# A change to a kernel

A Trainium2 kernel in raw Bass. Each change is traced through the code before it is run; then its result is given, and at the end why.

## The inputs

From the reference program:

~~~python
kernel_name = 'mk_seq_preln_d1_jaxref_r4_332231'
_drawn_inputs = setup_inputs
def setup_inputs(seed: int=0):
    np.random.seed(seed)
    _w = jnp.asarray
    def _L0_attn_setup():
        import jax, jax.numpy as jnp
        import numpy as np
        B, S, QD = (2, 1024, 512)
        H, D = (32, 64)
        INNER = H * D
        key = jax.random.key(seed)
        ks = jax.random.split(key, 6)
        scale = 1.0 / np.sqrt(QD)
        return {'hidden_states': jax.random.normal(ks[0], (B, S, QD), dtype=jnp.float32), 'Wq': jax.random.normal(ks[1], (QD, INNER), dtype=jnp.float32) * scale, 'Wk': jax.random.normal(ks[2], (QD, INNER), dtype=jnp.float32) * scale, 'Wv': jax.random.normal(ks[3], (QD, INNER), dtype=jnp.float32) * scale, 'Wo': jax.random.normal(ks[4], (INNER, QD), dtype=jnp.float32) * (1.0 / np.sqrt(INNER)), 'bo': jax.random.normal(ks[5], (QD,), dtype=jnp.float32) * 0.01}
    _L0_attn_in = _L0_attn_setup()
    def _L0_ffn_setup():
        import jax, jax.numpy as jnp
        import numpy as np
        E, TOP_K, D, H = (8, 2, 512, 352)
        B, S = (2, 512)
        key = jax.random.key(seed)
        ks = jax.random.split(key, 8)
        x = jax.random.normal(ks[0], (B, S, D), dtype=jnp.float32)
        gate_w = jax.random.normal(ks[1], (E, D), dtype=jnp.float32) * (1.0 / np.sqrt(D))
        gate_b = jax.random.normal(ks[2], (E,), dtype=jnp.float32) * 0.01
        bias = jnp.zeros((E,), dtype=jnp.float32)
        w1 = jax.random.normal(ks[3], (E, H, D), dtype=jnp.float32) * (1.0 / np.sqrt(D))
        b1 = jax.random.normal(ks[4], (E, H), dtype=jnp.float32) * 0.01
        w2 = jax.random.normal(ks[5], (E, D, H), dtype=jnp.float32) * (1.0 / np.sqrt(H))
        b2 = jax.random.normal(ks[6], (E, D), dtype=jnp.float32) * 0.01
        return {'x': x, 'gate_w': gate_w, 'gate_b': gate_b, 'bias': bias, 'w1': w1, 'b1': b1, 'w2': w2, 'b2': b2}
    _L0_ffn_in = _L0_ffn_setup()
    _d = {'L0_attn_hidden_states': _L0_attn_in['hidden_states'], 'L0_attn_Wq': _L0_attn_in['Wq'], 'L0_attn_Wk': _L0_attn_in['Wk'], 'L0_attn_Wv': _L0_attn_in['Wv'], 'L0_attn_Wo': _L0_attn_in['Wo'], 'L0_attn_bo': _L0_attn_in['bo'], 'L0_ffn_gate_w': _L0_ffn_in['gate_w'], 'L0_ffn_gate_b': _L0_ffn_in['gate_b'], 'L0_ffn_bias': _L0_ffn_in['bias'], 'L0_ffn_w1': _L0_ffn_in['w1'], 'L0_ffn_b1': _L0_ffn_in['b1'], 'L0_ffn_w2': _L0_ffn_in['w2'], 'L0_ffn_b2': _L0_ffn_in['b2']}
    _x0 = _d['L0_attn_hidden_states']
    _d['L0_attn_hidden_states'] = jax.random.normal(jax.random.fold_in(jax.random.key(seed), 1), (1, 2048, 512), dtype=_x0.dtype)
    del _x0
    return _d
def setup_inputs(seed=0):
    import zlib
    import numpy as np
    out = dict(_drawn_inputs(seed))
    spreads = {'L0_ffn_bias': (0.0, 0.1)}
    factors = {'L0_ffn_b1': 8.0, 'L0_ffn_b2': 8.0}
    for name, (base, spread) in spreads.items():
        noise = np.random.default_rng([zlib.crc32(name.encode()), seed]).standard_normal(out[name].shape)
        drawn = base * np.exp(spread * noise) if base else spread * noise
        out[name] = jnp.asarray(drawn.astype(out[name].dtype))
    for name, factor in factors.items():
        out[name] = (out[name] * factor).astype(out[name].dtype)
    return out
~~~

## The kernel

This version passes the check below. Parts that the changes do not touch are left out, as marked.

~~~python
from contextlib import ExitStack
import concourse.bass as bass
from concourse import mybir
F32 = mybir.dt.float32
F32R = mybir.dt.float32r
# ... lines 6 to 11 stand in the diff
AX_X = mybir.AxisListType.X
ds = bass.ds
P = 128
T = 2048
D = 512
INNER = 2048
HD = 64
NT = T // P
FB = D // P
CW = 512
NC = INNER // CW
# ... lines 23 to 25 left out
E = 8
H = 352
EH = E * H
HB = 3
HR = H - 2 * P
W1T = EH // P
NS = T * 2 // P + E - 1
TW = NS + 1
EROWS = T // P + 1
MROWS = E * EROWS + 1
FAR = 1e30
EPS = 1e-5
KB = 1024
# ... lines 39 to 49 stand in the diff
    xn = sb("xn", NT * D, 64 * KB)
# ... lines 51 to 59 left out
    at = sb("at", FB * CW, 168 * KB)
# ... lines 61 to 81 left out
    x_in = sb("x_in", D, 170 * KB)
# ... lines 83 to 89 stand in the diff
    ident = sb("ident", P, M0)
    ones = sb("ones", P, M0 + 512, F32R)
# ... lines 92 to 115 left out
    slot_token = sb("slot_token", TW, M0 + 7072, I32)
    slot_gate = sb("slot_gate", TW, M0 + 7232)
    tile_expert = sb("tile_expert", TW, M0 + 7392, I32)
    b1T = sb("b1T", HB * E, M0 + 7552)
    b2T = sb("b2T", FB * E, M0 + 7712)
    zero = sb("zero", D, 198 * KB)
    w1_hi = sb("w1_hi", FB * EH, 0, F32R)
    w1_lo = sb("w1_lo", FB * EH, 44 * KB, F32R)
    w2_hi = sb("w2_hi", E * HB * D, 88 * KB, F32R)
    w2_lo = sb("w2_lo", E * HB * D, 136 * KB, F32R)
# ... lines 126 to 132 stand in the diff
    meta_in = sb("meta_in", 2 * P, M0 + 3072)
    R2 = 196 * KB
    used = [R2]
    def small_sb(name, cols, dt=F32):
        at_ = used[0]
        used[0] += -(-(2 if dt is BF16 else 4) * cols // 32) * 32
        assert used[0] <= R2 + 4 * KB
        return sb(name, cols, at_, dt)
# ... lines 141 to 147 left out
    before = small_sb("before", P, BF16)
# ... lines 149 to 155 left out
    slot_i = [small_sb(f"slot_i{b}", 2, I32) for b in range(2)]
    vals = [small_sb(f"vals{b}", 4) for b in range(2)]
# ... lines 158 to 165 stand in the diff
    add_iota = sb("add_iota", TW, AT_END + 320, I32)
    n_e = small_sb("n_e", E)
    same2 = sb("same2", 2, AT_END + 480)
    add_after = sb("add_after", NS, M0 + 6656, I32)
    add_last = sb("add_last", 1, M0 + 6976, I32)
    far = sb("far", TW, M0 + 6816)
# ... lines 172 to 184 stand in the diff
        def pb(name, n=1):
            return ctx.enter_context(nc.psum_tensor(name, [P, n * 512], F32))
        def sem(name):
            return ctx.enter_context(nc.semaphore(name))
        pA = pb("pA", 4)
        pK = pb("pK", 2)
        pT = pb("pT", 1)
        pX = pb("pX", 1)
# ... lines 193 to 202 left out
        s_wq = [sem(f"s_wq{i}") for i in range(NC)]
# ... lines 204 to 227 left out
        wk_lo_ready = sem("wk_lo_ready")
# ... lines 229 to 251 left out
        q_put = sem("q_put")
# ... lines 253 to 259 left out
        xb_ready = sem("xb_ready")
# ... lines 261 to 267 stand in the diff
        score_put = sem("score_put")
        score_ready = sem("score_ready")
        dump_stored = sem("dump_stored")
# ... lines 271 to 280 left out
        w_put = sem("w_put")
        w_hi_ready = sem("w_hi_ready")
        w_lo_ready = sem("w_lo_ready")
# ... lines 284 to 298 left out
        experts_ready = sem("experts_ready")
        after_ready = sem("after_ready")
        meta_put = sem("meta_put")
        ids_ready = sem("ids_ready")
        far_ready = sem("far_ready")
# ... lines 304 to 312 stand in the diff
        h_ready = sem("h_ready")
        hT_put = sem("hT_put")
        hT_ready = sem("hT_ready")
        hT_hi_ready = sem("hT_hi_ready")
        hT_lo_ready = sem("hT_lo_ready")
# ... lines 318 to 320 left out
        WSTEPS = W1T + E * HB
        w_bank = lambda k: (pK, pK, pA, pA, pA, pA)[k % 6][:, (0, 1, 0, 1, 2, 3)[k % 6] * 512:((0, 1, 0, 1, 2, 3)[k % 6] + 1) * 512]
        PE_STEPS = [*range(4), 11, 15, 19, 22, 25, 31, 37]
        W1_SUBS = sum(k < W1T for k in PE_STEPS)
        DVE_STEPS = [k for k in range(WSTEPS) if k not in PE_STEPS]
# ... lines 326 to 341 left out
        by8 = lambda a: a.rearrange("p (n e) -> p n e", e=E)
        tiles_of, up_to, spare, past = (small[:, i * E:(i + 1) * E] for i in range(4))
        blocks = lambda a: a[:, :].rearrange("p (f n) -> p f n", f=FB)
        gw_bank = (pA[:, 0:512], pA[:, 512:1024], gw_late[:, 2 * D:3 * D])
# ... lines 346 to 356 stand in the diff
                sp.dma_start(wk_in[:, :].rearrange("p (f n) -> p f n", f=FB),
                             Wk[:, c * CW:(c + 1) * CW].rearrange("(f p) n -> p f n", p=P)).then_inc(s_wk, 16)
# ... lines 359 to 368 left out
            sp.dma_start(bo_b[:, :], bo.partition_broadcast(P)).then_inc(s_small, 16)
            sp.dma_start(gb_b[:, :], gate_b.partition_broadcast(P)).then_inc(s_small, 16)
            sp.dma_start(gb2_b[:, :], gbias.partition_broadcast(P)).then_inc(s_small, 16)
            for c in range(1, NC):
                sp.wait_ge(wk_lo_ready, c * FB)
                load_wk(c)
            def load_wq(c):
                sp.dma_start(wk_in[:, :].rearrange("p (f n) -> p f n", f=FB),
                             Wq[:, c * CW:(c + 1) * CW].rearrange("(f p) n -> p f n", p=P)).then_inc(s_wq[c], 16)
            def load_pair(n, b):
                sp.dma_start(wv_in[:, b * D:(b + 1) * D].rearrange("p (f n) -> p f n", f=FB),
                             Wv[:, ds(n * P, P)].rearrange("(f p) n -> p f n", p=P)).then_inc(s_wv[b], 16)
                sp.dma_start(wo_in[:, b * D:(b + 1) * D], Wo[ds(n * P, P), :]).then_inc(s_wv[b], 16)
            load_pair(0, 0)
            load_pair(1, 1)
            sp.wait_ge(wk_lo_ready, NC * FB)
            load_wq(0)
            sp.wait_ge(xnT_ready, NT)
            for g in range(4):
                sp.dma_start(xnT_dram[4 * g:4 * g + 4].rearrange("t p n -> p t n"),
                             xnT[:, 4 * g * D:4 * (g + 1) * D].rearrange("p (t n) -> p t n", t=4)
                             ).then_inc(xnT_stored, 16)
            with sp.Fori(1, NP // 2 - 2) as h:
                for b in range(2):
                    sp.wait_ge(m_put, 2 * h + (b - 1))
# ... lines 394 to 416 left out
            sp.dma_start(meta_rows[0:P, :], meta_src[:, :]).then_inc(meta_filled, 16)
# ... lines 418 to 424 stand in the diff
            def next_xnT(t):
                sp.wait_ge(xnT_hi_ready, t + (NC * NT + 2))
                sp.wait_ge(xnT_lo_ready, t + (NC * NT + 2))
                if not isinstance(t, int) or t + 2 < NT:
                    sp.dma_start(xnT_in[:, :], xnT_dram[ds(t + 2, 1)].rearrange("a p n -> (a p) n")).then_inc(s_xnTin, 16)
# ... lines 430 to 435 left out
            def tile_io(t):
                if not (isinstance(t, int) and t == 1):
                    next_xnT(t)
                sp.wait_ge(x2_ready, t)
# ... lines 440 to 447 stand in the diff
            load_w1(0, 4, s_w1a)
# ... lines 449 to 456 left out
            sp.wait_ge(q_put, NC * NT - 3)
            load_w1(6, 10, s_w1b)
            sp.wait_ge(q_put, NC * NT - 2)
# ... lines 460 to 467 stand in the diff
            load_w1(15, 16, s_w1c)
            load_w2(0)
            load_w2(1)
            sp.wait_ge(dots_done, E * (NT - 2))
            load_w1(17, W1T, s_w1c)
            sp.wait_ge(o_put, NC * NT)
            load_w1(16, 17, s_w1c)
            sp.wait_ge(x2_ready, NT)
# ... lines 476 to 498 stand in the diff
            pool.wait_ge(pool_own, 1)
            pool.affine_select(ident[:, :], ident[:, :], pattern=[[-1, P]], base=0, channel_multiplier=1,
# ... lines 501 to 506 left out
            def link(ins):
                linked[0] += 1
                ins.then_inc(pool_link, 1)
                pool.wait_ge(pool_link, linked[0])
            pool.memset(kacc[:, :], 0.0).then_inc(consts_ready, 1)
            def pool_operands(n):
                b = slice(n % 2 * D, (n % 2 + 1) * D)
                pool.wait_ge(operands_hi, n + 1)
                pool.tensor_tensor(wv_lo[:, b], wv_in[:, b], f(wv_hi[:, b]), ALU.subtract).then_inc(wv_lo_ready, 1)
# ... lines 516 to 524 left out
            pool.memset(zero[:, :], 0.0).then_inc(zero_ready, 1)
# ... lines 526 to 546 left out
            link(pool.affine_select(tri8[:, :].rearrange("p (a b) -> p a b", a=E), tri8[:, :].rearrange("p (a b) -> p a b", a=E),
                                    pattern=[[1, E], [-1, E]], base=0, channel_multiplier=0,
# ... lines 549 to 555 stand in the diff
            pool.wait_ge(meta_filled, 32)
            STEPS = 8
            pair2 = lambda a: a[:, :].rearrange("p (c e) -> p c e", c=2)
            over2 = lambda a: a[:, :].unsqueeze(1).to_broadcast([P, 2, E])
            def step(r, i, ins):
# ... lines 561 to 577 left out
            def put_slots(r, b):
# ... lines 579 to 581 left out
                step(r, 4, pool.tensor_tensor(pair2(prod), pair2(hot[b]), over2(slot8[b]), ALU.mult))
                step(r, 5, pool.tensor_tensor(pair2(prod)[:, :, 0:4], pair2(prod)[:, :, 0:4], pair2(prod)[:, :, 4:8], ALU.add))
# ... lines 584 to 613 stand in the diff
                if i == NS - 1:
                    last = pool.value_load(add_last[0:1, 0:1], min_val=16, max_val=16 * NS)
                    pool.wait_ge(s_add[i % 2], last)
# ... lines 617 to 625 left out
                rows = y_last[:, :] if i == NS - 1 else y[:, i % 2 * D:(i % 2 + 1) * D]
                pool.indirect_dma_start(out, bass.IndirectOffsetOnAxis(slot_token[:, i:i + 1].bitcast(U32), 0),
                                        rows, None, bounds_check=T - 1, oob_is_err=False,
                                        compute_op=ALU.add).then_inc(s_add[i % 2], 16)
            def put_b2(e):
                pool.tensor_copy(w2_in[e][:, :].rearrange("p (f n) -> p f n", f=FB)[:, :, H:H + 1],
                                 b2T[:, e * FB:(e + 1) * FB].unsqueeze(2)).then_inc(b2_put, 1)
# ... lines 633 to 638 stand in the diff
            def tab(ins):
                tabled[0] += 1
                ins.then_inc(table_step, 1)
                pool.wait_ge(table_step, tabled[0])
            def fold(a, n):
                while n > 1:
                    n //= 2
                    tab(pool.tensor_tensor(a[:, :, 0:n], a[:, :, 0:n], a[:, :, n:2 * n], ALU.add))
            pool.wait_ge(x2_ready, NT)
# ... lines 648 to 654 stand in the diff
# ... lines 655 to 665 left out
            pool.indirect_dma_start(meta_in[:, :], None, meta_rows, bass.IndirectOffsetOnAxis(meta_row[:, :].bitcast(U32), 0)
                                    ).then_inc(s_metain, 16)
# ... lines 668 to 686 stand in the diff
            tab(pool.tensor_scalar(padt[:, 0:NS], padt[:, 0:NS], E - 0.5, None, ALU.is_ge))
            tab(pool.tensor_tensor(same[:, 0:NS - 1], same[:, 0:NS - 1], padt[:, 1:NS], ALU.add))
# ... lines 689 to 691 left out
            tab(pool.tensor_tensor(same2[:, 0:1], same2[:, 1:2], padt[:, NS - 1:NS], ALU.add))
            tab(pool.tensor_scalar(same2[:, 1:2], same2[:, 0:1], 1.0, -16.0, ALU.min, ALU.mult))
# ... lines 694 to 703 stand in the diff
            pool.dma_reset()
        @block.scalar
        def _(act):
            def split_wk(c, b):
# ... lines 708 to 712 left out
                nc.scalar.copy(wk_hi[:, at_:at_ + CW], wk_in[:, b * CW:(b + 1) * CW]).then_inc(wk_hi_ready, 1)
# ... lines 714 to 716 left out
            def put_xnT(t):
                act.wait_ge(xnT_put, t + 1)
                nc.scalar.copy(xnT[:, ds(t * D, D)], pT[:, :]).then_inc(xnT_ready, 1)
# ... lines 720 to 965 left out
# ... lines 966 to 971 stand in the diff
                act.wait_ge(w_sub_put, PE_STEPS.index(k) + 1)
                src, rows, dst = w_step(k, w1_lo, w2_lo, w_bank(k))
                nc.scalar.copy(dst, src).then_inc(w_act_ready, 1)
            act.wait_ge(o_put, NC * NT)
# ... lines 976 to 987 left out
            for k in range(6, WSTEPS - 2):
# ... lines 989 to 1038 stand in the diff
                dve.wait_ge(sqrt_ready, n + 1)
                nc.vector.reciprocal(rs[:, 1:2], rs[:, 0:1]).then_inc(rstd_step, 1)
                dve.wait_ge(rstd_step, 4 * n + 1)
                nc.vector.tensor_scalar(rs[:, 2:3], mv[:, 1:2], EPS, rs[:, 1:2], ALU.add, ALU.mult).then_inc(rstd_step, 1)
                dve.wait_ge(rstd_step, 4 * n + 2)
                nc.vector.tensor_scalar(rs[:, 3:4], rs[:, 2:3], rs[:, 1:2], -0.5, ALU.mult, ALU.mult).then_inc(rstd_step, 1)
                dve.wait_ge(rstd_step, 4 * n + 3)
                nc.vector.tensor_scalar(rs[:, 4:5], rs[:, 3:4], 1.5, rs[:, 1:2], ALU.add, ALU.mult).then_inc(rstd_step, 1)
# ... lines 1047 to 1057 left out
            def normalize1(t):
                newton_rstd(t)
                normalize(xn[:, ds(t * D, D)], xn[:, ds(t * D, D)]).then_inc(xn_ready, 1)
            def lo(dst, src, hi):
                return nc.vector.tensor_tensor(dst, src, f(hi), ALU.subtract)
# ... lines 1063 to 1190 left out
            def dve_qsT(m, b):
                dve.wait_ge(qsT_hi_ready, m + 1)
                s = slice(b * CW, (b + 1) * CW)
                lo(qsT_lo[:, s], pA[:, (2 + b) * 512:(3 + b) * 512], qsT_hi[:, s]).then_inc(qsT_lo_ready, 1)
            def dve_qx(t, b):
                dve.wait_ge(xnT_hi_ready, t + (NC * NT + 1))
                s = slice(b * D, (b + 1) * D)
                lo(xnT_lo[:, s], xnT_in[:, :], xnT_hi[:, s]).then_inc(xnT_lo_ready, 1)
            def residual(t):
# ... lines 1200 to 1203 left out
                o = pA[:, 512:1024] if isinstance(t, int) and t == 1 else pX[:, :]
                nc.vector.tensor_tensor(x2[:, :], o, xb[:, :], ALU.add).then_inc(x2_ready, 1)
# ... lines 1206 to 1224 stand in the diff
                    dve.wait_ge(score_put, 1 if t == 0 else 2)
                    s, dots_of = scores_pe[:, :], pT[:, 0:E]
                else:
                    dve.wait_ge(dots_done, E * t)
# ... lines 1229 to 1240 left out
                nc.vector.tensor_copy(topi[:, ds(t * E, E)], topi8[:, :]).then_inc(top_kept, 1)
# ... lines 1242 to 1351 left out
            def w_lo(k):
                dve.wait_ge(w_hi_ready, k + 1)
                src, rows, dst = w_step(k, w1_lo, w2_lo, w_bank(k))
# ... lines 1355 to 1359 left out
            def tiles_per_expert():
# ... lines 1361 to 1368 left out
                v.tensor_tensor(c8, by8(tri8[:, :]), many(tiles_of, E), ALU.mult).then_inc(tiles_step, 1)
# ... lines 1370 to 1379 left out
            v.tensor_copy(slot_token[:, :], pX[:, 0:TW]).then_inc(ids_ready, 1)
            v.tensor_copy(far[:, :], pX[:, TW:2 * TW]).then_inc(far_ready, 1)
            lo_steps(META_AT, WSTEPS - 2)
            def hT_fill():
                dve.wait_ge(w_put, WSTEPS)
                v.memset(hT[96:128, 2 * P:3 * P], 0.0).then_inc(hT_ones, 1)
                dve.wait_ge(hT_ones, 1)
                v.memset(hT[96:97, 2 * P:3 * P], 1.0).then_inc(hT_ones, 1)
# ... lines 1388 to 1433 stand in the diff
        def _(pe):
            def three(dst, lhs, rhs, start, stop):
                nc.tensor.matmul(dst, lhs[0], rhs[0], start=start, stop=False)
                nc.tensor.matmul(dst, lhs[0], rhs[1], start=False, stop=False)
                return nc.tensor.matmul(dst, lhs[1], rhs[0], start=False, stop=stop)
            def two(pair, at, n):
                return (pair[0][:, at:at + n] if isinstance(at, int) else pair[0][:, ds(at, n)],
                        pair[1][:, at:at + n] if isinstance(at, int) else pair[1][:, ds(at, n)])
            pe.wait_ge(ident_ready, 1)
            def transpose_xn(t, b):
# ... lines 1444 to 1446 left out
                for i in range(FB):
                    last = nc.tensor.transpose(pT[:, i * P:(i + 1) * P], xn[:, t * D + i * P:t * D + (i + 1) * P], ident[:, :])
                last.then_inc(xnT_put, 1)
            def project_k(n, c, b):
# ... lines 1451 to 1453 left out
                for i in range(FB):
                    if isinstance(n, int) and n == 0:
                        pe.wait_ge(wk_lo_ready, i + 1)
                    last = three(pK[:, b * 512:(b + 1) * 512], two((xnT_hi, xnT_lo), b * D + i * P, P),
                                 two((wk_hi, wk_lo), c * (FB * CW) + i * CW, CW), i == 0, i == FB - 1)
                last.then_inc(kproj_done, 1)
            def accumulate_at(n, b, start=False, stop=False):
                pe.wait_ge(xn_lo_ready, n + 1)
                pe.wait_ge(k_lo_ready, n + 1)
                for i in range(FB):
                    last = three(pA[:, i * 512:(i + 1) * 512], two((xn_hi, xn_lo), b * D + i * P, P),
# ... lines 1465 to 1533 left out
            def project_q(m, t, c, b):
# ... lines 1535 to 1543 left out
                for i in range(FB):
                    last = three(pK[:, bank * 512:(bank + 1) * 512], two((xnT_hi, xnT_lo), b * D + i * P, P),
# ... lines 1546 to 1555 left out
            def times_m(m, c, b, o):
# ... lines 1557 to 1559 left out
                for j in range(CB):
                    last = three(o, two((qsT_hi, qsT_lo), b * CW + j * P, P),
# ... lines 1562 to 1573 left out
            def transpose_xn2(t):
                pe.wait_ge(xn2_ready, t + 1)
                for i in range(FB):
                    last = nc.tensor.transpose(pT[:, i * P:(i + 1) * P], xn2[:, i * P:(i + 1) * P], ident[:, :])
# ... lines 1578 to 1695 left out
            def subtract_hi(k):
                pe.wait_ge(w_hi_ready, k + 1)
                raw(k, False)
                dst, rows, hi = w_step(k, w1_hi, w2_hi, w_bank(k))
# ... lines 1700 to 1726 left out
            def meta_transpose():
# ... lines 1728 to 1730 left out
                nc.tensor.transpose(pX[:, TW:2 * TW], m[:, :, 1], ident[0:TW, 0:TW]).then_inc(meta_put, 1)
            for k in range(16, WSTEPS - 2):
                w_transpose(k)
                if k - 2 in PE_STEPS:
# ... lines 1735 to 1762 stand in the diff
                if not (isinstance(i, int) and (i == 0 or i >= NS - 2)):
                    pe.wait_ge(y_ready, i)
                for n in range(HB):
# ... lines 1766 to 1768 left out
                    last = three(y_bank(i), hs, (w2_hi[0:w, ds(at_, D)], w2_lo[0:w, ds(at_, D)]),
                                 n == 0, n == HB - 1)
# ... lines 1771 to 1796 stand in the diff
            pe_y(NS - 3, 0, expert(NS - 3))
            pe_hT(NS - 1)
# ... lines 1799 to 1818 left out
~~~

## The check

Each version is built for the chip and then run in the instruction-level simulator with its race detector on. The run must end, and the outputs must be finite and agree with the reference within bounds. A version can fail by a data race, a semaphore race, a deadlock, NaN or inf, wrong values, a read of memory that it has not written, or a refusal by the build. The simulator fills memory that was never written with NaN and refuses most reads of bytes that still belong to an earlier tile.

## Change 1, to the kernel above

~~~diff
--- before.py
+++ after.py
@@ -6,6 +6,7 @@
 BF16 = mybir.dt.bfloat16
 F16 = mybir.dt.float16
 I32 = mybir.dt.int32
+U16 = mybir.dt.uint16
 U32 = mybir.dt.uint32
 ALU = mybir.AluOpType
 ACT = mybir.ActivationFunctionType
@@ -39,11 +40,11 @@
 BASE = 16512
 def block_kernel(nc, x, Wq, Wk, Wv, Wo, bo, gate_w, gate_b, gbias, w1, b1, w2, b2, out):
     xnT_dram = nc.dram_tensor("xnT_dram", (NT, P, D), F32, kind="Internal").ap()
-    xn2_dram = nc.dram_tensor("xn2_dram", (T + P, D), F32, kind="Internal").ap()
+    xr_dram = nc.dram_tensor("xr_dram", (MROWS * P, 2 * D), U16, kind="Internal").ap()
     meta_dram = nc.dram_tensor("meta_dram", (MROWS * P, 2), F32, kind="Internal").ap()
     meta_rows = meta_dram.rearrange("(r p) v -> r (p v)", p=P)
     def sb(name, cols, at, dt=F32, parts=P):
-        assert at + (2 if dt in (BF16, F16) else 4) * cols <= 229344 - BASE, name
+        assert at + (2 if dt in (BF16, F16, U16) else 4) * cols <= 229344 - BASE, name
         return nc.alloc_sbuf_tensor_at(name, [parts, cols], dt, offset=BASE + at)
     wk_hi = sb("wk_hi", FB * INNER, 0, F32R)
     wk_lo = sb("wk_lo", FB * INNER, 32 * KB, F32R)
@@ -83,7 +84,9 @@
     xb = sb("xb", D, 172 * KB)
     x2 = sb("x2", D, 174 * KB)
     xn2 = sb("xn2", D, 176 * KB)
-    gprod = [sb("gprod0", D, 178 * KB), sb("gprod1", D, 201 * KB)]
+    xp = sb("xp", 2 * D, 178 * KB, U16)
+    xp_last = sb("xp_last", 2 * D, 102 * KB, U16)
+    gprod = sb("gprod", D, 201 * KB)
     gw_b = sb("gw_b", 5 * D, 180 * KB)
     gw_late = sb("gw_late", 3 * D, 190 * KB)
     M0 = 200 * KB
@@ -126,7 +129,8 @@
     w1_at = [(n * KB) for n in (152, 154, 156, 158, 190, 192, *range(104, 122, 2), 134, 136, 194, 182, 184, 186, 188)]
     w1_in = [sb(f"w1_in{k}", D, w1_at[k]) for k in range(W1T)]
     W2C = H + 1
-    w2_at = [122 * KB, 122 * KB + 5664, 156 * KB + 5664, 156 * KB, 156 * KB + 2 * 5664, 156 * KB + 3 * 5664,
+    W2M = 156 * KB - 128
+    w2_at = [122 * KB, 122 * KB + 5664, W2M + 5664, W2M, W2M + 2 * 5664, W2M + 3 * 5664,
              184 * KB, 184 * KB + 5664]
     w2_in = [sb(f"w2_in{e}", FB * W2C, w2_at[e]) for e in range(E)]
     meta_src = sb("meta_src", 2 * P, M0 + 1024)
@@ -158,8 +162,8 @@
     iota32 = sb("iota32", P, used[0], I32)
     cmp = small_sb("cmp", TW * E)
     small = small_sb("small", 6 * E)
-    meta_row = small_sb("meta_row", 1, I32)
-    AT_END = 195 * KB + 384
+    meta_row = sb("meta_row", 1, M0 + 8000, I32)
+    AT_END = M0 + 4096
     padt = sb("padt", TW, AT_END)
     add_base = sb("add_base", NS, AT_END + 160)
     same = sb("same", NS, AT_END + 320)
@@ -172,13 +176,11 @@
     gate_e = sb("gate_e", TW, M0 + 7840)
     gT_hi = sb("gT_hi", D, 184 * KB, F32R)
     gT_lo = sb("gT_lo", D, 186 * KB, F32R)
-    g1_hi = sb("g1_hi", D, M0 + 1024, F32R)
-    g1_lo = sb("g1_lo", D, M0 + 3072, F32R)
-    h_in = sb("h_in", H, 188 * KB)
-    hT = sb("hT", HB * P, 188 * KB + 1408)
-    hT_hi = [sb("hT_hi0", HB * P, 190 * KB + 896, F32R), sb("hT_hi1", HB * P, M0 + 5120, F32R)]
-    hT_lo = [sb("hT_lo0", HB * P, 192 * KB + 384, F32R), sb("hT_lo1", HB * P, 193 * KB + 896, F32R)]
-    xg = sb("xg", 2 * D, 196 * KB)
+    gx = sb("gx", D, 188 * KB)
+    h_in = sb("h_in", H, 190 * KB)
+    hT_hi = [sb("hT_hi0", HB * P, 190 * KB + 1408, F32R), sb("hT_hi1", HB * P, M0 + 5120, F32R)]
+    hT_lo = [sb("hT_lo0", HB * P, 190 * KB + 2944, F32R), sb("hT_lo1", HB * P, 190 * KB + 4480, F32R)]
+    xgT = [sb(f"xgT{b}", 2 * D, (196 + 2 * b) * KB, U16) for b in range(2)]
     y_last = sb("y_last", D, 198 * KB)
     y = sb("y", 2 * D, M0 + 1024)
     with ExitStack() as ctx:
@@ -261,7 +263,8 @@
         x2_ready = sem("x2_ready")
         x2_stored = sem("x2_stored")
         xn2_ready = sem("xn2_ready")
-        xn2_stored = sem("xn2_stored")
+        xp_ready = sem("xp_ready")
+        s_xr = sem("s_xr")
         dots_done = sem("dots_done")
         xn2T_put = sem("xn2T_put")
         xn2T_ready = sem("xn2T_ready")
@@ -304,9 +307,10 @@
         tanh_ready = sem("tanh_ready")
         gates_ready = sem("gates_ready")
         hT_ones = sem("hT_ones")
-        s_g = [sem(f"s_g{i}") for i in range(2)]
+        s_xt = [sem(f"s_xt{i}") for i in range(2)]
+        rec_lo = sem("rec_lo")
+        rec_hi = sem("rec_hi")
         s_add = [sem(f"s_add{i}") for i in range(2)]
-        gT_put = sem("gT_put")
         gT_hi_ready = sem("gT_hi_ready")
         gT_lo_ready = sem("gT_lo_ready")
         h_put = sem("h_put")
@@ -346,11 +350,9 @@
         m_bank = lambda n: pA[:, 0:512] if isinstance(n, int) and n >= NP - 4 else pX[:, :]
         halves = lambda a: a[:, :].rearrange("p (a n) -> p a n", a=2)
         y_bank = lambda i: pA[:, (i - (NS - 2)) * 512:(i - (NS - 3)) * 512] if isinstance(i, int) and i >= NS - 2 else pK[:, 512:1024]
-        second = lambda i: isinstance(i, int) and i == 1
-        h_bank = lambda i: pA[:, 1024:1024 + H] if second(i) else pK[:, 0:H]
-        g_bank = lambda i: pA[:, 1536:2048] if second(i) else pT[:, :]
-        hT_bank = lambda i: pA[:, 0:512] if second(i) else pX[:, :]
-        g_of = lambda i: (g1_hi, g1_lo) if second(i) else (gT_hi, gT_lo)
+        hT = pT[:, 0:HB * P]
+        planes = lambda a: a[:, :].rearrange("p (h n) -> p h n", h=2)
+        words = lambda a: a[:, :].bitcast(U16).rearrange("p (n h) -> p h n", h=2)
         @block.sync
         def _(sp):
             def load_wk(c):
@@ -418,7 +420,6 @@
             sp.dma_start(meta_rows[P:MROWS, :], meta_src[0:MROWS - P, :]).then_inc(meta_filled, 16)
             sp.wait_ge(zero_ready, 1)
             sp.dma_start(out[T:T + P, :], zero[:, :]).then_inc(dump_stored, 16)
-            sp.dma_start(xn2_dram[T:T + P, :], zero[:, :]).then_inc(dump_stored, 16)
             def load_w1(first, last, s_w1):
                 for k in range(first, last):
                     sp.dma_start(w1_in[k][:, :], w1_rows[k * P:(k + 1) * P, :]).then_inc(s_w1, 16)
@@ -440,8 +441,6 @@
                 sp.dma_start(out[ds((t - 1) * P, P), :], x2[:, :]).then_inc(x2_stored, 16)
                 sp.wait_ge(xb_ready, t + 1)
                 sp.dma_start(x_in[:, :], x[ds((t + 1) * P, P), :]).then_inc(s_xin, 16)
-                sp.wait_ge(xn2_ready, t)
-                sp.dma_start(xn2_dram[ds((t - 1) * P, P), :], xn2[:, :]).then_inc(xn2_stored, 16)
             tile_io(1)
             tile_io(2)
             sp.wait_ge(wq_lo_ready, 2 * NC)
@@ -460,8 +459,6 @@
             load_w1(10, 14, s_w1b)
             sp.wait_ge(x2_ready, NT - 1)
             sp.dma_start(out[(NT - 2) * P:(NT - 1) * P, :], x2[:, :]).then_inc(x2_stored, 16)
-            sp.wait_ge(xn2_ready, NT - 1)
-            sp.dma_start(xn2_dram[(NT - 2) * P:(NT - 1) * P, :], xn2[:, :]).then_inc(xn2_stored, 16)
             sp.wait_ge(q_put, NC * NT - 1)
             load_w1(14, 15, s_w1b)
             sp.wait_ge(q_put, NC * NT)
@@ -476,23 +473,33 @@
             load_w2(2)
             load_w2(4)
             sp.dma_start(out[(NT - 1) * P:NT * P, :], x2[:, :]).then_inc(x2_stored, 16)
-            sp.wait_ge(xn2_ready, NT)
-            sp.dma_start(xn2_dram[(NT - 1) * P:NT * P, :], xn2[:, :]).then_inc(xn2_stored, 16)
             sp.wait_ge(w_sub_put, 4)
             load_w2(3)
             sp.wait_ge(xn2T_put, 2)
             sp.wait_ge(x2_stored, 16 * NT)
-            sp.wait_ge(xn2_stored, 16 * NT)
+            sp.wait_ge(xp_ready, NT)
+            sp.wait_ge(s_xr, 32 * (NT - 1))
             load_w2(5)
             sp.wait_ge(w_put, W1T)
             sp.wait_ge(w_sub_put, W1_SUBS)
             sp.wait_ge(s_metain, 16)
             for e in range(6, E):
                 load_w2(e)
+            def load_tile(i):
+                if i >= 2:
+                    sp.wait_ge(rec_lo, i - 1)
+                    sp.wait_ge(rec_hi, i - 1)
+                row = sp.value_load(meta_row[i:i + 1, 0:1], min_val=0, max_val=MROWS - 1)
+                sp.dma_start_transpose(xgT[i % 2][:, :].rearrange("p (c n) -> p c n", n=P),
+                                       xr_dram[ds(row * P, P), :]).then_inc(s_xt[i % 2], 16)
+            sp.wait_ge(experts_ready, 1)
+            sp.wait_ge(s_xr, 32 * NT)
+            for i in range(NS):
+                load_tile(i)
             sp.wait_ge(s_add[0], 16 * (NS // 2 + 1))
             sp.wait_ge(s_add[1], 16 * (NS // 2))
             sp.wait_ge(x2_stored, 16 * NT)
-            sp.wait_ge(dump_stored, 32)
+            sp.wait_ge(dump_stored, 16)
         @block.gpsimd
         def _(pool):
             pool.memset(ident[:, :], 1.0).then_inc(pool_own, 1)
@@ -549,7 +556,7 @@
                                     compare_op=ALU.is_ge, fill=0.0))
             link(pool.memset(cum[0][:, :], 0.0))
             link(pool.memset(ones_b[:, :], 1.0))
-            pool.wait_ge(dump_stored, 32)
+            pool.wait_ge(dump_stored, 16)
             pool.affine_select(before[:, :], ones_b[:, :], pattern=[[1, P]], base=0, channel_multiplier=-1,
                                compare_op=ALU.is_gt, fill=0.0).then_inc(r_consts, 1)
             pool.wait_ge(r_consts, 1)
@@ -584,30 +591,42 @@
                 step(r, 6, pool.tensor_tensor(pair2(prod)[:, :, 0:2], pair2(prod)[:, :, 0:2], pair2(prod)[:, :, 2:4], ALU.add))
                 step(r, 7, pool.tensor_tensor(pair2(prod)[:, :, 0:1], pair2(prod)[:, :, 0:1], pair2(prod)[:, :, 1:2], ALU.add))
                 step(r, 8, pool.tensor_copy(slot_i[b][:, :].unsqueeze(2), pair2(prod)[:, :, 0:1]))
+                rows = xp_last if isinstance(r, int) and r == NT - 1 else xp
+                pool.wait_ge(xp_ready, r + 1)
+                pool.nop(nofuse=True)
+                for c in range(2):
+                    pool.indirect_dma_start(xr_dram, bass.IndirectOffsetOnAxis(slot_i[b][:, c:c + 1].bitcast(U32), 0),
+                                            rows[:, :], None).then_inc(s_xr, 16)
                 for c in range(2):
                     pool.indirect_dma_start(meta_dram, bass.IndirectOffsetOnAxis(slot_i[b][:, c:c + 1].bitcast(U32), 0),
                                             vals[b][:, 2 * c:2 * c + 2], None).then_inc(s_meta[b], 16)
+            def put_planes(t):
+                last = isinstance(t, int) and t == NT - 1
+                pool.wait_ge(xn2_ready, t + 1)
+                if not (isinstance(t, int) and t == 0 or last):
+                    pool.wait_ge(s_xr, 32 * t)
+                if last:
+                    pool.wait_ge(q_put, NC * NT)
+                pool.nop(nofuse=True)
+                pool.tensor_copy(planes(xp_last if last else xp), words(xn2)).then_inc(xp_ready, 1)
             put_xb(1)
             put_xb(2)
+            put_planes(0)
             put_mask(0, 0, None)
             put_slots(0, 0)
             put_xb(3)
+            put_planes(1)
             put_mask(1, 1, None)
             put_slots(1, 1)
             with pool.Fori(2, NT // 2) as h:
                 for b in range(2):
+                    put_planes(2 * h + (b - 2))
                     put_mask(2 * h + (b - 2), b, 32 * h - 32)
                     put_xb(2 * h + b)
                     put_slots(2 * h + (b - 2), b)
+            put_planes(NT - 2)
             put_mask(NT - 2, 0, 32 * (NT // 2 - 1))
             put_slots(NT - 2, 0)
-            def gather(i):
-                if i == 0:
-                    pool.wait_ge(ids_ready, 1)
-                if i >= 2:
-                    pool.wait_ge(gT_put, i - 1)
-                pool.indirect_dma_start(xg[:, i % 2 * D:(i % 2 + 1) * D], None, xn2_dram,
-                                        bass.IndirectOffsetOnAxis(slot_token[:, i:i + 1].bitcast(U32), 0)).then_inc(s_g[i % 2], 16)
             def add_out(i):
                 if i >= 3:
                     other = pool.value_load(add_after[0:1, i - 1:i], min_val=16, max_val=16 * NS)
@@ -633,6 +652,7 @@
             pool.wait_ge(q_put, NC * NT)
             put_b2(0)
             put_b2(1)
+            put_planes(NT - 1)
             put_mask(NT - 1, 1, 32 * (NT // 2 - 1))
             put_slots(NT - 1, 1)
             tabled = [0]
@@ -648,7 +668,6 @@
             pool.wait_ge(qs_ready, NC * NT)
             pool.wait_ge(o_put, NC * NT)
             pool.wait_ge(x2_stored, 16 * NT)
-            pool.wait_ge(xn2_stored, 16 * NT)
             pool.wait_ge(dots_done, E * (NT - 2))
             pool.wait_ge(xn2T_put, 2)
             for e in range(2, 6):
@@ -668,19 +687,15 @@
             tab(pool.tensor_tensor(by8(cmp[:, :]), wide(iota_j[:, :], E), many(up_to, TW), ALU.subtract))
             tab(pool.tensor_scalar(by8(cmp[:, :]), by8(cmp[:, :]), 0.0, None, ALU.is_ge))
             fold(by8(cmp[:, :]), E)
+            tab(pool.tensor_copy(padt[:, :].unsqueeze(2), by8(cmp[:, :])[:, :, 0:1]))
+            pool.tensor_scalar(tile_expert[:, :], padt[:, :], float(E - 1), None, ALU.min).then_inc(experts_ready, 1)
             pool.wait_ge(w_put, W1T)
             pool.wait_ge(w_sub_put, W1_SUBS)
-            tab(pool.tensor_copy(padt[:, :].unsqueeze(2), by8(cmp[:, :])[:, :, 0:1]))
-            pool.tensor_scalar(tile_expert[:, :], padt[:, :], float(E - 1), None, ALU.min).then_inc(experts_ready, 1)
             put_b2(6)
             put_b2(7)
-            gather(0)
-            gather(1)
-            gather(2)
             pool.wait_ge(experts_ready, 1)
             tab(pool.iota(add_iota[:, :], pattern=[[16, TW // 2], [0, 2]], base=16, channel_multiplier=0))
             tab(pool.tensor_copy(add_base[:, :], add_iota[:, 0:NS]))
-            gather(3)
             tab(pool.tensor_tensor(same[:, :], padt[:, 1:TW], padt[:, 0:NS], ALU.subtract))
             tab(pool.tensor_scalar(same[:, :], same[:, :], 0.0, None, ALU.is_equal))
             tab(pool.tensor_tensor(same2[:, 0:1], padt[:, NS - 1:NS], padt[:, NS - 3:NS - 2], ALU.subtract))
@@ -694,10 +709,8 @@
             tab(pool.tensor_scalar(add_last[:, :], same2[:, 1:2], float(16 * (NS // 2)), None, ALU.add))
             pool.tensor_copy(add_after[:, :], same[:, :]).then_inc(after_ready, 1)
             pool.wait_ge(after_ready, 1)
-            gather(4)
+            pool.wait_ge(ids_ready, 1)
             for i in range(NS):
-                if i + 5 < NS:
-                    gather(i + 5)
                 add_out(i)
             pool.wait_ge(s_add[0], 16 * (NS // 2 + 1))
             pool.wait_ge(s_add[1], 16 * (NS // 2))
@@ -966,6 +979,8 @@
             act_qsT(4 * NT - 1, 1)
             def w_hi(k):
                 act.wait_ge(w_put, k + 1)
+                if k == W1T + 2 * HB + 1:
+                    act.wait_ge(s_xr, 32 * NT)
                 src, rows, dst = w_step(k, w1_hi, w2_hi, w_bank(k))
                 nc.scalar.copy(dst, src).then_inc(w_hi_ready, 1)
             def w_act_lo(k):
@@ -989,50 +1004,56 @@
                 w_hi(k)
                 if k - 2 in PE_STEPS:
                     w_act_lo(k - 2)
+            def act_rec(i, b):
+                act.wait_ge(s_xt[b], 16 * (i // 2) + 16 if isinstance(i, int) else 8 * i + (16 - 8 * b))
+                if isinstance(i, int) and i == 0:
+                    act.wait_ge(w_put, WSTEPS)
+                else:
+                    act.wait_ge(gT_lo_ready, i)
+                nc.scalar.copy(words(gx)[:, 0, :], planes(xgT[b])[:, 0, :]).then_inc(rec_lo, 1)
             def act_gT(i):
-                act.wait_ge(gT_put, i + 1)
-                if not (isinstance(i, int) and i < 2):
+                act.wait_ge(rec_hi, i + 1)
+                act.wait_ge(rec_lo, i + 1)
+                if not (isinstance(i, int) and i == 0):
                     act.wait_ge(h_put, i)
-                nc.scalar.copy(g_of(i)[0][:, :], g_bank(i)).then_inc(gT_hi_ready, 1)
+                nc.scalar.copy(gT_hi[:, :], gx[:, :]).then_inc(gT_hi_ready, 1)
             def act_h(i):
                 act.wait_ge(h_put, i + 1)
                 if not (isinstance(i, int) and i == 0):
                     act.wait_ge(hT_put, i)
-                nc.scalar.copy(h_in[:, :], h_bank(i)).then_inc(h_ready, 1)
+                nc.scalar.copy(h_in[:, :], pK[:, 0:H]).then_inc(h_ready, 1)
             def act_silu(i, e):
                 act.wait_ge(hT_put, i + 1)
                 if not (isinstance(i, int) and i == 0):
                     act.wait_ge(hT_lo_ready, i)
                 for b in range(HB):
                     w = min(P, H - b * P)
-                    last = nc.scalar.activation(hT[0:w, b * P:(b + 1) * P], hT_bank(i)[0:w, b * P:(b + 1) * P], ACT.Silu,
+                    last = nc.scalar.activation(hT[0:w, b * P:(b + 1) * P], pX[0:w, b * P:(b + 1) * P], ACT.Silu,
                                                 bias=b1T[0:w, ds(b * E + e, 1)])
                 last.then_inc(hT_ready, 1)
-            def act_tile_e(i, e=None, last=False):
+            def act_tile_e(i, b, e=None, last=False):
+                if not last:
+                    act_rec(i + 1, 1 - b)
                 act_h(i)
                 if not last:
                     act_gT(i + 1)
                 if e is None:
                     e = act.value_load(tile_expert[0:1, ds(i, 1)], min_val=0, max_val=E - 1)
                 act_silu(i, e)
-            act.wait_ge(w_put, W1T + 3 * (E - 1))
-            act_gT(0)
             for k in range(WSTEPS - 2, WSTEPS):
                 w_hi(k)
-            act_gT(1)
+            act_rec(0, 0)
+            act_gT(0)
             act.wait_ge(far_ready, 1)
             nc.scalar.activation(gate_e[:, :], far[:, :], ACT.Tanh, scale=0.5).then_inc(tanh_ready, 1)
             act.wait_ge(experts_ready, 1)
-            first_expert = act.value_load(tile_expert[0:1, 0:1], min_val=0, max_val=E - 1)
             act.wait_ge(hT_ones, 2)
-            act_h(0)
-            act_h(1)
-            act_gT(2)
-            act_silu(0, first_expert)
-            act_silu(1, act.value_load(tile_expert[0:1, 1:2], min_val=0, max_val=E - 1))
-            with act.Fori(2, NS - 1) as i:
-                act_tile_e(i)
-            act_tile_e(NS - 1, last=True)
+            for i in range(2):
+                act_tile_e(i, i, act.value_load(tile_expert[0:1, i:i + 1], min_val=0, max_val=E - 1))
+            with act.Fori(1, NS // 2) as h:
+                for b in range(2):
+                    act_tile_e(2 * h + b, b)
+            act_tile_e(NS - 1, 0, last=True)
         @block.vector
         def _(dve):
             def newton_rstd(n):
@@ -1206,19 +1227,19 @@
             def layernorm2(t):
                 newton_rstd(NT + t)
                 if not (isinstance(t, int) and t == 0):
-                    dve.wait_ge(xn2_stored, 16 * t)
+                    dve.wait_ge(xp_ready, t)
                     dve.wait_ge(xn2T_put, 1)
                 normalize(xn2[:, :], x2[:, :]).then_inc(xn2_ready, 1)
             def dots(t, first, last):
                 dve.wait_ge(xn2_ready, t + 1)
                 for e in range(first, last):
                     w = gw_b[:, e * D:(e + 1) * D] if e < 5 else gw_bank[e - 5]
-                    if isinstance(t, int) and t == 1 and e < 2:
+                    if isinstance(t, int) and t == 1 and e < 1:
                         dve.wait_ge(xn2T_ready, 1)
                         dve.wait_ge(score_put, 1)
                     else:
-                        dve.wait_ge(dots_done, E * t + (e - 1 - E))
-                    nc.vector.scalar_tensor_tensor(out=gprod[e % 2][:, :], in0=xn2[:, :], scalar=1.0, in1=w, op0=ALU.mult,
+                        dve.wait_ge(dots_done, E * t + (e - E))
+                    nc.vector.scalar_tensor_tensor(out=gprod[:, :], in0=xn2[:, :], scalar=1.0, in1=w, op0=ALU.mult,
                                                    op1=ALU.mult, accum_out=scores[:, e:e + 1]).then_inc(dots_done, 1)
             def put_scores(t):
                 if isinstance(t, int) and t in (0, NT - 1):
@@ -1388,46 +1409,57 @@
             def put_gates():
                 dve.wait_ge(tanh_ready, 1)
                 v.tensor_scalar(slot_gate[:, :], gate_e[:, :], -0.5, 0.5, ALU.mult, ALU.add).then_inc(gates_ready, 1)
+            def dve_rec(i, b):
+                dve.wait_ge(s_xt[b], 16 * (i // 2) + 16 if isinstance(i, int) else 8 * i + (16 - 8 * b))
+                if isinstance(i, int) and i == 0:
+                    dve.wait_ge(w_put, WSTEPS)
+                else:
+                    dve.wait_ge(gT_lo_ready, i)
+                v.tensor_copy(words(gx)[:, 1, :], planes(xgT[b])[:, 1, :]).then_inc(rec_hi, 1)
             def dve_gT(i):
                 dve.wait_ge(gT_hi_ready, i + 1)
-                lo(g_of(i)[1][:, :], g_bank(i), g_of(i)[0][:, :]).then_inc(gT_lo_ready, 1)
+                lo(gT_lo[:, :], gx[:, :], gT_hi[:, :]).then_inc(gT_lo_ready, 1)
             def dve_hT(i, b):
                 dve.wait_ge(hT_ready, i + 1)
                 if not (isinstance(i, int) and i < 2):
                     dve.wait_ge(y_put, i - 1)
-                v.tensor_copy(hT_hi[b][:, :], hT[:, :]).then_inc(hT_hi_ready, 1)
+                v.tensor_copy(hT_hi[b][:, :], hT).then_inc(hT_hi_ready, 1)
                 dve.wait_ge(hT_hi_ready, i + 1)
-                lo(hT_lo[b][:, :], hT[:, :], hT_hi[b][:, :]).then_inc(hT_lo_ready, 1)
+                lo(hT_lo[b][:, :], hT, hT_hi[b][:, :]).then_inc(hT_lo_ready, 1)
             def dve_y(i, b, added):
                 dve.wait_ge(y_put, i + 1)
                 if not (isinstance(i, int) and i < 2):
                     dve.wait_ge(s_add[b], added)
                 v.tensor_scalar(y[:, b * D:(b + 1) * D], y_bank(i), slot_gate[:, ds(i, 1)], None,
                                 ALU.mult).then_inc(y_ready, 1)
-            dve_gT(0)
+            dve_rec(0, 0)
             for k in range(WSTEPS - 2, WSTEPS):
                 w_lo(k)
+            dve_gT(0)
             hT_fill()
+            put_gates()
+            dve_rec(1, 1)
             dve_gT(1)
-            put_gates()
+            dve_hT(0, 0)
+            dve_rec(2, 0)
             dve_gT(2)
-            dve_hT(0, 0)
             dve_hT(1, 1)
             dve.wait_ge(gates_ready, 1)
             dve.wait_ge(after_ready, 1)
             for i in range(2, 4):
+                dve_rec(i + 1, 1 - i % 2)
                 dve_gT(i + 1)
                 dve_y(i - 2, i % 2, 0)
                 dve_hT(i, i % 2)
             with dve.Fori(2, NS // 2) as h:
                 for b in range(2):
+                    dve_rec(2 * h + (b + 1), 1 - b)
                     dve_gT(2 * h + (b + 1))
                     dve_y(2 * h + (b - 2), b, 16 * h - 16)
                     dve_hT(2 * h + b, b)
             dve_y(NS - 3, 0, 16 * (NS // 2) - 16)
             dve_hT(NS - 1, 0)
             dve_y(NS - 2, 1, 16 * (NS // 2) - 16)
-            dve.wait_ge(gT_put, NS - 1)
             dve.wait_ge(y_put, NS)
             v.tensor_scalar(y_last[:, :], y_bank(NS - 1), slot_gate[:, NS - 1:NS], None, ALU.mult).then_inc(y_ready, 1)
         @block.tensor
@@ -1735,28 +1767,21 @@
                     subtract_hi(k - 2)
                 if k == 35:
                     meta_transpose()
-            def pe_gT(i, b):
-                pe.wait_ge(s_g[b], 16 * (i // 2) + 16 if isinstance(i, int) else 8 * i + (16 - 8 * b))
-                if not (isinstance(i, int) and i < 2):
-                    pe.wait_ge(gT_lo_ready, i)
-                for n in range(FB):
-                    last = nc.tensor.transpose(g_bank(i)[:, n * P:(n + 1) * P], xg[:, b * D + n * P:b * D + (n + 1) * P], ident[:, :])
-                last.then_inc(gT_put, 1)
             def pe_h(i, e):
                 pe.wait_ge(gT_lo_ready, i + 1)
-                if not (isinstance(i, int) and i < 2):
+                if not (isinstance(i, int) and i < 1):
                     pe.wait_ge(h_ready, i)
                 for n in range(FB):
-                    last = three(h_bank(i), two(g_of(i), n * P, P), two((w1_hi, w1_lo), e * H + n * EH, H),
+                    last = three(pK[:, 0:H], two((gT_hi, gT_lo), n * P, P), two((w1_hi, w1_lo), e * H + n * EH, H),
                                  n == 0, n == FB - 1)
                 last.then_inc(h_put, 1)
             def pe_hT(i):
                 pe.wait_ge(h_ready, i + 1)
-                if not (isinstance(i, int) and i < 2):
+                if not (isinstance(i, int) and i < 1):
                     pe.wait_ge(hT_ready, i)
                 for n in range(HB):
                     w = min(P, H - n * P)
-                    last = nc.tensor.transpose(hT_bank(i)[0:w, n * P:(n + 1) * P], h_in[:, n * P:n * P + w], ident[:, :])
+                    last = nc.tensor.transpose(pX[0:w, n * P:(n + 1) * P], h_in[:, n * P:n * P + w], ident[:, :])
                 last.then_inc(hT_put, 1)
             def pe_y(i, b, e):
                 pe.wait_ge(hT_lo_ready, i + 1)
@@ -1771,26 +1796,21 @@
                 last.then_inc(y_put, 1)
             def expert(i):
                 return pe.value_load(tile_expert[0:1, ds(i, 1)], min_val=0, max_val=E - 1)
-            pe_gT(0, 0)
             for k in range(WSTEPS - 2, WSTEPS):
                 w_transpose(k)
             pe.wait_ge(experts_ready, 1)
             first_expert = expert(0)
-            pe.wait_ge(w_lo_ready, DVE_STEPS.index(41) + 1)
-            pe_gT(1, 1)
             pe.wait_ge(w_lo_ready, len(DVE_STEPS) - 2)
             pe.wait_ge(w_act_ready, len(PE_STEPS))
             pe_h(0, first_expert)
+            pe_hT(0)
             pe_h(1, expert(1))
-            pe_hT(0)
-            pe_gT(2, 0)
             pe.wait_ge(w_lo_ready, len(DVE_STEPS))
             pe_hT(1)
             with pe.Fori(1, NS // 2) as h:
                 for b in range(2):
                     i = 2 * h + b
                     pe_h(i, expert(i))
-                    pe_gT(2 * h + (b + 1), 1 - b)
                     pe_y(2 * h + (b - 2), b, expert(2 * h + (b - 2)))
                     pe_hT(i)
             pe_h(NS - 1, expert(NS - 1))
~~~

### Trace

1. Hunks in order.
 - Imports: `U16`.
 - DRAM: `xn2_dram` (T+P rows, fp32) is replaced by `xr_dram`, (MROWS*P, 1024) uint16. `sb` counts 2 bytes for U16.
 - SBUF: `xp` 178 KB, `xp_last` 102 KB, one `gprod` at 201 KB; `W2M` moves `w2_in[2..5]` down by 128 bytes; `meta_row` to M0+8000; `AT_END` to M0+4096; new `gx`, `xgT[0..1]`; `h_in`, `hT_hi[0]`, `hT_lo` move.
 - Semaphores: `xp_ready`, `s_xr`, `s_xt`, `rec_lo`, `rec_hi` in; `xn2_stored`, `s_g`, `gT_put` out.
 - PSUM: `hT` is now `pT[:, 0:384]`; second banks in pA dropped.
 - SP: stores to `xn2_dram` and its zero rows go; `load_tile` does DMA transposes; `dump_stored` 32 becomes 16.
 - Pool: `put_planes`, scatters into `xr_dram`, gathers removed, table steps reordered.
 - ACT, DVE: `act_rec`/`dve_rec` rebuild fp32 in `gx`; expert loops rewritten. `dots` waits for one more.
 - PE: `pe_gT` removed.

2. Space. `gate_e` is M0+7840..8000 and `meta_row` M0+8000..8004: 204800+8004 = 212804, against 229344-16512 = 212832. It fits. `gx` is 188..190 KB, `h_in` ends at 190 KB+1408, `hT_hi0` at +2944, `hT_lo0` at +4480, `hT_lo1` at +6016, below 196 KB.

3. Does `w2_in[5]` hit `xp`? `W2M` = 159616; +3*5664 = 176608; +5648 = 182256, below 182272 = 178 KB. It covers `xn2`, and `sp.wait_ge(xn2T_put, 2)` with `sp.wait_ge(xp_ready, NT)` closes that. `w2_in[3]` now takes the last 128 bytes of 154..156 KB; `sp.wait_ge(w_sub_put, 4)` covers w1 steps 0..3, so those inputs are consumed.

4. The same 128 bytes lie in `w2_lo` chunk 9 (k=31). They hold f=0, columns 0..31 of `w2_in[3]`, read only by steps n=0, which is k=31. Step 31 is in `PE_STEPS`, so its raw re-read precedes `w_sub_put` and then the ACT lo write. Closed.

5. `xp_last` at 102 KB is `w2_hi` chunk (102-88)/2 = 7, which is k = W1T+7 = 29. `if k == W1T + 2 * HB + 1: act.wait_ge(s_xr, 32 * NT)` gives 22+6+1 = 29. It matches.

6. `dots`: before (t, e) the count is 8(t-1)+e; the wait is `E * t + (e - E)`. For t=1, e=1 it is 1; for t=2, e=0 it is 8. One `gprod` is thus serialised.

7. `AT_END` overlaps `y` (M0+1024..5120). The first `dve_y` comes after `dve.wait_ge(after_ready, 1)`, and `after_ready` follows the last read of `same`. `meta_in` ends at M0+4096. Other tenants of M0+4096 are left out.

8. `xgT[0]` at 196 KB overlaps the `small_sb` area. `meta_row` has moved out of it. `y_last` shares 198 KB with `xgT[1]`; its last tile is 37, consumed long before `y_put` reaches NS.

9. The transposed layout. A row of `xr_dram` is 512 low halves, then 512 high halves. Transposing 128 rows by 1024 columns gives chunks c=0..7 with feature on the partition; c=0..3 is the low plane. `words(gx)[:, 0, :]` receives it, at c*128+token, as `gT_hi` wants. The dtype is 2 bytes, 128 rows, the destination SBUF, issued from SP: legal by the Trainium skill's DMA page. One stream transposes.

10. `s_xt`: tile i waits 16*(i//2)+16. `load_tile(i)` waits `rec_lo` and `rec_hi` at i-1, so tile i-2 is consumed. At i=2 that is 1; at i=38 it is 37. One DMA per semaphore is in flight.

11. The pipeline. ACT tile 0: `act_rec(1)` needs `gT_lo_ready` 1 (from `dve_gT(0)`), `act_h(0)`, then `act_gT(1)` needs `rec_hi` 2, `h_put` 1. DVE runs `dve_rec(1)`, `dve_gT(1)`, then `dve_hT(0)`, which needs `act_silu(0)`. PE runs `pe_h(0)`, `pe_hT(0)`, `pe_h(1)`. No cycle. In the middle, i=10: `act_gT(11)` waits `h_put` 11 and `rec_hi` 12, fed by `dve_rec(11)`, placed before `dve_hT(10)`. At the end, `pe_h(38)` has `gT_lo_ready` 39 from h=18, b=1. Closed.

12. PSUM: pT is written by ACT and the DVE memset, read by DVE. `hT_fill` waits `w_put` WSTEPS; ACT's first Silu waits `hT_ones` 2; later ones wait `hT_lo_ready`. `pe_h(0)` on pK bank 0 waits for the lo steps to k=43, the last in pK.

13. `s_xr`. `put_planes(t)` waits 32*t, except t=NT-1. SP waits `s_xr, 32 * (NT - 1)` = 480. Can increments of tile 15's scatters meet it? `put_planes(15)` skips the wait, so tile 15's scatters may be issued while tile 14's are in flight; both add to `s_xr`. The skill's DMA page warns that two DMAs sharing one semaphore can fill each other's count. No printed Pool wait orders them. This is a possible semaphore race, though tile 14's DMAs have normally landed by then.

14. Who writes `xr_dram` before `load_tile` reads it? The only writers are the two indirect DMAs per tile, at `slot_i`: 2*T = 4096 rows of 2048 bytes. The region has MROWS*P = 137*128 = 17536 rows. `meta_dram`, with the same indexing, is pre-filled over all rows by `meta_rows[0:P, :]` and `meta_rows[P:MROWS, :]`. `xr_dram` has no fill; its name is new, so no left-out line holds one.

15. Are unwritten rows read? Each load takes 128 rows starting at `row * P`. NS*P = 39*128 = 4992 slots against 4096 written: at least 896 rows loaded are padding, in partial tiles or spare ones. Before, padding ids went to the zeroed `xn2_dram[T:T+P]`, and that fill has been removed. So on every schedule, unwritten rows enter `xgT`.

16. What follows? Memory never written holds NaN. With both 16-bit halves of that pattern joined, `gx` most likely holds fp32 NaN in the padding columns, which `nc.scalar.copy(gT_hi[:, :], gx[:, :])` reads. `pe_h` keeps it in the padding tokens' rows. In those rows `y` holds NaN times gate. How the fill looks in a uint16 tensor is not stated, which leaves some room.

17. Weighing. The unwritten padding rows are certain on every run; the `s_xr` count of step 13 is only possible in timing, though an order-based detector could name it. The 16-bit DMA does not itself read floats, so the first sign is expected as NaN at the rebuilt `gx` and the expert matmuls. Forecast: failure by NaN.

Verdict before the run: it produces NaN or inf (chance of passing: 22 in 100).

### Result

The version failed with a semaphore race.

~~~text
SemaphoreRace: Pool (I-1633) increments semaphore 182:s_xr from 480 to 496 and is not ordered after SP (I-435)'s wait for it >= 480, which can be met by Pool (I-1577) (incremented it to 464), Pool (I-1580) (incremented it to 480) and also by Pool (I-1580) (incremented it to 480) and this update: on hardware the wait may pass after either.
~~~

## Trying a fix

Step 13 found this: SP's wait at 480 is `32 * (NT - 1)`, and Pool's I-1633, 480 to 496, is tile 15's first scatter, which the `last` exemption in `put_planes` leaves unordered after I-1580. Pool must wait for 480 before issuing it; no other tile is exempted wrongly.

~~~diff
--- before.py
+++ after.py
@@ -604,5 +604,5 @@
                 last = isinstance(t, int) and t == NT - 1
                 pool.wait_ge(xn2_ready, t + 1)
-                if not (isinstance(t, int) and t == 0 or last):
+                if not (isinstance(t, int) and t == 0):
                     pool.wait_ge(s_xr, 32 * t)
                 if last:
~~~

Pool now passes `s_xr` at 480 before `put_slots(NT - 1, 1)`, so both late increments follow every increment that SP counted. The count needs only scatters already issued, so no deadlock arises, and no space changes. The unfilled padding rows of `xr_dram` remain: they may surface as NaN in `gx`, although `bounds_check=T - 1` likely keeps padding rows out of the result if transposes pass values through. That leaves the outcome near even. Chance of passing: 50 in 100.

The patched version read memory that it had not written, or went out of bounds.

~~~text
RuntimeError: Attempt to read data for DRAM tensor xr_dram accessed memory that's partially uninitialized
~~~

### A second try, on top of the first

The first fault is gone: the semaphore race no longer appears, and a fault that it hid now shows, the one of steps 14 and 15. The message names only `xr_dram`, a read of partly unwritten memory, and no instruction. The transposing load in `load_tile` fits: it reads 128 rows from `row * P`. The scatters write 2*T = 4096 rows, whereas NS*P = 39*128 = 4992 rows are loaded, so at least 896 were never written. The change removed the zero rows that padding used in `xn2_dram` and gave `xr_dram` none. Which rows are padding depends on routing, so every row needs a value before the first scatter. `zero` holds 2048 bytes per partition, exactly one row of `xr_dram`; MROWS copies cover it. Pool's `dump_stored` wait precedes all scatters and must count those copies.

~~~diff
--- before.py
+++ after.py
@@ -421,4 +421,6 @@
             sp.wait_ge(zero_ready, 1)
             sp.dma_start(out[T:T + P, :], zero[:, :]).then_inc(dump_stored, 16)
+            for r in range(MROWS):
+                sp.dma_start(xr_dram[r * P:(r + 1) * P, :], zero[:, :].bitcast(U16)).then_inc(dump_stored, 16)
             def load_w1(first, last, s_w1):
                 for k in range(first, last):
@@ -500,5 +502,5 @@
             sp.wait_ge(s_add[1], 16 * (NS // 2))
             sp.wait_ge(x2_stored, 16 * NT)
-            sp.wait_ge(dump_stored, 16)
+            sp.wait_ge(dump_stored, 16 * (MROWS + 1))
         @block.gpsimd
         def _(pool):
@@ -557,5 +559,5 @@
             link(pool.memset(cum[0][:, :], 0.0))
             link(pool.memset(ones_b[:, :], 1.0))
-            pool.wait_ge(dump_stored, 16)
+            pool.wait_ge(dump_stored, 16 * (MROWS + 1))
             pool.affine_select(before[:, :], ones_b[:, :], pattern=[[1, P]], base=0, channel_multiplier=-1,
                                compare_op=ALU.is_gt, fill=0.0).then_inc(r_consts, 1)
~~~

All 137*128 rows become zero before Pool scatters, so every transposing load reads written memory and padding rebuilds as 0.0. The full count, 16*138 = 2208, orders each fill before the scatters and before the reuse of `zero`; SP issues all fills without waiting on Pool's later work, so no cycle arises. The risks are the large count, 137 more DMAs, and later faults not yet reached, such as the interleaved halves of `gx` or the transpose's layout. Chance of passing: 66 in 100.

The patched version passed the check.

The passing run confirms both patches together: the wait for 480 closes the race, and the 137 fills cure the unwritten read (not run on a chip). The fills were not tested without the wait. The first try said that Pool "must wait for 480"; that is one way, as ordering tile 15's increments after SP's wait would be safe too. As far as the printed buffers show, the added Pool wait only quiets the check, whereas the fills mend a real read of unwritten rows. Given up are Pool's overlap of tile 15's `put_planes` with tile 14's scatters, and Pool's routing start, which now waits for every fill. That padding "used" the zero rows of `xn2_dram` is likely, as the ids come from left-out lines. The count of 896 counts loads and supposes that no written row is loaded twice; the lines that set `meta_row` are left out.

## Why change 1 failed

For a wait for at least a count, an increment that the wait did not count is safe when it is ordered after the wait, or after the increments that the wait counted. The message states the case in which neither holds. In the passing kernel SP waited at this place for `xn2_stored` at `16 * NT`, the full total, so no later increment existed.

The second rule is the check's own: inputs apart, a load may read only memory that the program has written. Before the change, rows T to T+P of `xn2_dram` were zeroed and the tiles were stored in the rest.

The Trainium skill's DMA page says that the early pass is real on trn2. By the printed addresses the wait for 480 guards nothing: `w2_in[5]` spans 176608 to 182256, and `xp` starts at 182272. `load_tile` and the guarded `w_hi` wait for 512, the whole total. For this race only the checker objects, as far as the printed buffers show; not run on a chip.

The trace in hindsight. Step 13 found the two tiles' scatters and the wait value 480, but closed with "tile 14's DMAs have normally landed by then"; step 17 called it "only possible in timing" and ranked it below the padding rows. Assumed without checking: that an unordered increment counts only if the schedule realises it. The check names a race detector, and no printed Pool wait orders tile 15's scatters, so that finding was certain on every schedule.

Order of meeting also decided it. `load_tile` starts only after `sp.wait_ge(s_xr, 32 * NT)`, which needs tile 15's scatters, so the race is met before any padding row is read.

Steps 14 and 15 named the second fault rightly, and the run of the first try bears them out. Steps 16 and 17 expected its first sign as NaN at `gx`; the simulator instead refused the read of `xr_dram` itself. Whether NaN would have followed was not run.

To carry over. When a wait counts only part of a semaphore's total, check that each increment it does not count is ordered after that wait or after the increments it counts. If one is not, and the wait can be met by it in place of a counted one, rank the race as certain under an order-based detector, and ask which fault the program meets first. A second fault found in the trace still has to be mended.
